# A change to a kernel

A Trainium2 kernel in raw Bass. Each change is traced through the code before it is run; then its result is given, and at the end why.

## The inputs

The reference program's inputs, by name, type and shape:

~~~text
x: float32 [8, 256, 128]
ctx_1024: float32 [8, 256, 128]
L0_attn_W_qkv: float32 [384, 128]
L0_attn_b_qkv: float32 [384]
L0_attn_W_out: float32 [128, 128]
L0_attn_b_out: float32 [128]
L0_xattn_Wq: float32 [128, 128]
L0_xattn_bq: float32 [128]
L0_xattn_Wk: float32 [128, 128]
L0_xattn_bk: float32 [128]
L0_xattn_Wv: float32 [128, 128]
L0_xattn_bv: float32 [128]
L0_ffn_scores: float32 [512, 8]
L0_ffn_expert_weights: float32 [512, 2]
L0_ffn_top_experts: int32 [512, 2]
L0_ffn_w1: float32 [128, 1024]
L0_ffn_w2: float32 [1024, 128]
L1_attn_W_qkv: float32 [384, 128]
L1_attn_b_qkv: float32 [384]
L1_xattn_Wq: float32 [128, 128]
L1_xattn_bq: float32 [128]
L1_xattn_Wk: float32 [128, 128]
L1_xattn_bk: float32 [128]
L1_xattn_Wv: float32 [128, 128]
L1_xattn_bv: float32 [128]
L1_xattn_Wo: float32 [128, 128]
L1_xattn_bo: float32 [128]
L1_ffn_routing_token: float32 [128]
L1_ffn_gamma_l: float32 [128]
L1_ffn_w1_l: float32 [64, 128]
L1_ffn_b1_l: float32 [64]
L1_ffn_w2_l: float32 [128, 64]
L1_ffn_b2_l: float32 [128]
L1_ffn_gamma_h: float32 [128]
L1_ffn_w1_h: float32 [512, 128]
L1_ffn_b1_h: float32 [512]
L1_ffn_w2_h: float32 [128, 512]
L1_ffn_b2_h: float32 [128]
~~~

## The kernel

This version passes the check below. Parts that the changes do not touch are left out, as marked.

~~~python
import concourse.bass as bass
from concourse import mybir
from contextlib import ExitStack
import numpy as np
fp32 = mybir.dt.float32
bf16 = mybir.dt.bfloat16
int32 = mybir.dt.int32
ALU = mybir.AluOpType
ACT = mybir.ActivationFunctionType
AX = mybir.AxisListType
B, S, D = 8, 256, 128
P = 128
NT = S // P
H, DH = 16, 8
G = 4
NG = H // G
EPS = 1e-5
L = 4
FT = 4
NF = 8
NC = 5
KEFF = 144.0
TOPK = 128
NEVER = -3e38
TOP_HALVES_AHEAD = (3, 1)
BLOCKS = (25, 24)
LEVEL0 = 62.0
SHIFT_AT = (2, 4)
TOP = 80.0
LN2 = float(np.log(2.0))
KV_AT = {-2: (8, 14), -1: (0, 2, 4, 10, 12, 14)}
FIRST = (0, B)
UP_AT = (2, 5, 8, 12, 14)
AHEAD = 2
AHEAD_C = 3
SELF = (0, 2)
def build(nc, t):
    ctx = ExitStack()
    with ctx:
        def sb(name, shape, dt=fp32):
            return ctx.enter_context(nc.sbuf_tensor(name + "_sb", shape, dt))
        def ps(name, shape, dt=fp32):
            return ctx.enter_context(nc.psum_tensor(name, shape, dt))
        def sem(name):
            return ctx.enter_context(nc.semaphore(name))
# ... lines 46 to 61 left out
        parts = sb("parts", [P, 2, 2, 3, S], bf16)
        stack = sb("stack", [P, 3, 2, H, S], bf16)
        v_aug = sb("v_aug", [P, 4, NT, H, 32])
        negmax = sb("negmax", [P, 2, NT, H], bf16)
        maxrow = sb("maxrow", [DH, 2, 2, S], bf16)
        probT = sb("probT", [P, 8, NT, S])
        uT = sb("uT", [P, 2, NG, S])
# ... lines 69 to 90 left out
        f_wsum = sb("f_wsum", [P, FT])
        route = sb("route", [P, D])
        s_tok = sb("s_tok", [P, B, NT])
        z = sb("z", [P, 2, NT, D])
        z_stats = sb("z_stats", [P, 2, NT, 6])
        z_mv = sb("z_mv", [P, B, NT, 2])
        z_rstd = sb("z_rstd", [P, B, NT])
        s_junk = sb("s_junk", [P, D])
        rnorm = sb("rnorm", [P, B, NT])
        xr = sb("xr", [P, 2, NT, D])
        xrT = sb("xrT", [P, B * S])
        d_w1 = sb("d_w1", [P, NC, P])
        d_b1 = sb("d_b1", [P, NC])
        d_w2 = sb("d_w2", [P, NC, D])
        d_b2 = sb("d_b2", [P, 2, D])
        gamma = sb("gamma", [P, 2])
        stack_free = stack[:, :, :, :, :].rearrange("p s a h n -> p (s a h n)").bitcast(fp32)
        d_hT = stack_free[:, 0:8 * NC * P].rearrange("p (u f q) -> p u f q", u=2, f=NC)
        heavy = stack_free[:, 8 * NC * P:8 * NC * P + B * S].rearrange("p (t d) -> p t d", d=D)
        rows_free = iter(range(8 * NC * P + B * S, 3 * H * S, S))
        def row():
            first = next(rows_free)
            return stack_free[0:B, first:first + S]
        s_row = row()
        shifted = row()
        e_row = row()
        k_inv = sb("k_inv", [B, S])
        min_junk = row()
        level = sb("level", [B, 2])
        exponent = sb("exponent", [B, 1], int32)
        expo_f = sb("expo_f", [B, 1])
        shift = sb("shift", [B, 1])
        ones = sb("ones", [B, S])
        at_one = row()
        n_at_one = sb("n_at_one", [B, 1])
        place = row()
        highest = row()
        inv_level = sb("inv_level", [B, 1])
        score = row()
        work = [row(), row()]
        top8 = sb("top8", [B, 8])
        weight = row()
        w_tok = sb("w_tok", [P, NT, B])
        s1_ps = [ps(f"s1_ps{i}", [P, NT, S]) for i in range(2)]
        s2_ps = [ps(f"s2_ps{i}", [P, NT, S]) for i in range(2)]
        pv_ps = [ps(f"pv_ps{i}", [P, 2, S]) for i in range(2)]
        prep_ps = ps("prep_ps", [P, 2, S])
        out_ps = ps("out_ps", [P, 512])
        prep_bf = prep_ps[:, :, :].bitcast(bf16)
        scratch = [nc.dram_tensor(f"scratch{i}", [2, 3, DH, H, S], bf16).ap() for i in range(2)]
        x_in = [sem(f"x_in{i}") for i in range(4)]
        w_in, w_cross_in, w_rest_in = sem("w_in"), sem("w_cross_in"), sem("w_rest_in")
        ctx_in = [sem(f"ctx_in{i}") for i in range(2)]
        kv_psum, kv_copied, v_ctx_ready = sem("kv_psum"), sem("kv_copied"), sem("v_ctx_ready")
        fill_ready = sem("fill_ready")
        filled = [sem(f"filled{i}") for i in range(3)]
        v_aug_ready, pool_const = sem("v_aug_ready"), sem("pool_const")
        stats_ready, mv_ready, rstd_step, rstd_ready, xn_ready = (
            sem("stats_ready"), sem("mv_ready"), sem("rstd_step"), sem("rstd_ready"), sem("xn_ready"))
        xnT_psum, xnT_ready, qk_psum, qk_ready = sem("xnT_psum"), sem("xnT_ready"), sem("qk_psum"), sem("qk_ready")
        part1_ready, rest_ready, parts_ready = sem("part1_ready"), sem("rest_ready"), sem("parts_ready")
        v_psum, v_ready = sem("v_psum"), sem("v_ready")
        scratch_in = [sem(f"scratch_in{i}") for i in range(2)]
        stacked = [sem(f"stacked{i}") for i in range(3)]
        s1_psum, max_ready, maxT_psum, maxT_ready = sem("s1_psum"), sem("max_ready"), sem("maxT_psum"), sem("maxT_ready")
        max_in = [[sem(f"max_in{i}{hf}") for hf in range(2)] for i in range(3)]
        s2_psum, exp_ready, pv_psum, uT_ready = sem("s2_psum"), sem("exp_ready"), sem("pv_psum"), sem("uT_ready")
        u_psum, inv_ready, o_ready = sem("u_psum"), sem("inv_ready"), sem("o_ready")
        oT_psum, oT_ready, y_psum = sem("oT_psum"), sem("oT_ready"), sem("y_psum")
        biased, x_ready = sem("biased"), sem("x_ready")
        causal_step = sem("causal_step")
        sc_psum, mask_step, negmax1_ready, bias_ready, prob_ready = (
            sem("sc_psum"), sem("mask_step"), sem("negmax1_ready"), sem("bias_ready"), sem("prob_ready"))
        probT_psum, probT_ready, o1_psum, inv1_ready, x_mid = (
            sem("probT_psum"), sem("probT_ready"), sem("o1_psum"), sem("inv1_ready"), sem("x_mid"))
        f_in, f_stats_ready, f_mv_ready, f_rstd_ready, f_xn_ready = (
            sem("f_in"), sem("f_stats_ready"), sem("f_mv_ready"), sem("f_rstd_ready"), sem("f_xn_ready"))
        f_xnT_psum, f_xnT_ready, f_h_psum, f_h_ready, f_y_psum, f_wsum_ready, f_x = (
            sem("f_xnT_psum"), sem("f_xnT_ready"), sem("f_h_psum"), sem("f_h_ready"), sem("f_y_psum"), sem("f_wsum_ready"), sem("f_x"))
        d_in, d_folded, s_tok_ready, z_stats_ready, z_mv_ready, z_ready, rn_step, rn_ready = (
            sem("d_in"), sem("d_folded"), sem("s_tok_ready"), sem("z_stats_ready"), sem("z_mv_ready"), sem("z_ready"), sem("rn_step"), sem("rn_ready"))
        xr_ready, xrT_psum, xrT_ready, light_bias = sem("xr_ready"), sem("xrT_psum"), sem("xrT_ready"), sem("light_bias")
        d_h_psum, d_h_ready, d_y_psum, light_done, heavy_copied, heavy_ready = (
            sem("d_h_psum"), sem("d_h_ready"), sem("d_y_psum"), sem("light_done"), sem("heavy_copied"), sem("heavy_ready"))
        shift_step, top_step, pick_step, score_step = sem("shift_step"), sem("top_step"), sem("pick_step"), sem("score_step")
        s_row_psum, s_row_ready, chain, shifted_ready, e_ready = (
            sem("s_row_psum"), sem("s_row_ready"), sem("chain"), sem("shifted_ready"), sem("e_ready"))
        weight_ready, w_psum, w_ready, x_final = (
            sem("weight_ready"), sem("w_psum"), sem("w_ready"), sem("x_final"))
        out_done = [sem(f"out_done{i}") for i in range(4)]
        block = ctx.enter_context(nc.Block())
        MANY = (0, B)
        def has(n, lo):
            return lo <= n < lo + B
        def prepared(i, lo):
            if lo == 0 and i + 3 < B + AHEAD:
                return i + 3
            if lo == B and lo + AHEAD_C <= i + 3 < lo + B:
                return item(i + 3)
            return None
        def v_count(n):
            return n + 1 if n < B else max(B, n + 1 - B)
        def in_middle(n):
            return B + AHEAD <= n < 3 * B + AHEAD_C
        def ahead(i, d):
            return [n for n in (i + d, i + d + 1) if n - i == d + (n >= 3 * B) and in_middle(n)]
        FFN_STEP = B + 5
        def at(lo, first, second):
            return second if lo else first
        def steps_of(lo):
            return range(-3, B) if lo == 0 else range(B - 1, 2 * B + 2)
        def item(m):
            return m if m < B else m + 2 * B
        def batch(n):
            return n % B if n < 2 * B else (n + FT // NT) % B
        def tiles(n):
            return slice(NT * batch(n), NT * batch(n) + NT)
        def last_tiles(b):
            return tiles(3 * B + b)
        def many(n):
            return n if n < B else n - 2 * B
        out_ps2 = out_ps[:, :].rearrange("p (t q) -> p t q", q=S)
        def up_bank(c):
            return (s1_ps if c < NC else s2_ps)[c % 2][:, :, :].rearrange("p t q -> p (t q)")
        def heavy_bank(b):
            return s1_ps[b % 2][:, 0, :].rearrange("p (t d) -> p t d", d=D)
        def light_bank(b):
            return (prep_ps, out_ps2)[b % 2][:, 0, :].rearrange("p (t d) -> p t d", d=D)
        def split(eng, m):
            n, u = m, m % 2
            eng.wait_ge(part1_ready, n + 1)
            eng.tensor_tensor(rest[:, :, :], qkf[:, u], parts[:, u, :, 0, :], ALU.subtract).then_inc(rest_ready, 1)
            eng.tensor_tensor(parts[:, u, :, 1, :], qkf[:, u], parts[:, u, :, 0, :], ALU.subtract).then_inc(rest_ready, 1)
            eng.wait_ge(rest_ready, 2 * n + 2)
            eng.tensor_tensor(parts[:, u, :, 2, :], rest[:, :, :], parts[:, u, :, 1, :], ALU.subtract).then_inc(parts_ready, 1)
            eng.wait_ge(parts_ready, n + 1)
        @block.sync
        def _(sp):
            def load_x(c):
                tiles = slice(4 * c, 4 * c + 4)
                sp.dma_start(x_all[:, tiles, :], t["x"].rearrange("b (t p) d -> p (b t) d", p=P)[:, tiles, :]).then_inc(x_in[c], 16)
            load_x(0)
            sp.dma_start(w_att[:, 0:1, :, :], t["w_att"][0:1].rearrange("l w p d -> p l w d")).then_inc(w_in, 16)
            sp.dma_start(b_qk[:, :, :], t["b_qk"]).then_inc(w_in, 16)
            sp.dma_start(b_vo[:, :, :, :].rearrange("p l w d -> p (l w d)"), t["b_vo"].rearrange("l w d -> (l w d)").partition_broadcast(P)).then_inc(w_in, 16)
            def fill_stack(s3):
                sp.dma_start(stack[6 * DH:96, s3].rearrange("p a h n -> p (a h) n"),
                             fill[6 * DH:96, :].unsqueeze(1).broadcast_to([96 - 6 * DH, 2 * H, S])).then_inc(filled[s3], 16)
                sp.dma_start(stack[96:97, s3, 1], fill[96:97, :].unsqueeze(1).broadcast_to([1, H, S])).then_inc(filled[s3], 16)
            sp.wait_ge(fill_ready, 2)
            fill_stack(0)
            load_x(1)
            sp.dma_start(w_att[:, 1:2, :, :], t["w_att"][1:2].rearrange("l w p d -> p l w d")).then_inc(w_cross_in, 16)
            def load_ctx(part):
                half = slice(part * B * S // 2, (part + 1) * B * S // 2)
                sp.dma_start(ctxT[:, half], t["ctxT"][:, half]).then_inc(ctx_in[part], 16)
            load_ctx(0)
            def load_for_later(i):
                if i == -2:
                    load_ctx(1)
                if i in (-2, -1):
                    fill_stack(i + 3)
                    load_x(i + 4)
                if i == 0:
                    sp.dma_start(w_att[:, 2:L, :, :], t["w_att"][2:L].rearrange("l w p d -> p l w d")).then_inc(w_rest_in, 16)
                if i == 3:
                    sp.dma_start(f_w1[:, :, :], t["f_w1"]).then_inc(f_in, 16)
                    sp.dma_start(f_ew[:, :, :], t["f_ew"]).then_inc(f_in, 16)
                if i == 4:
                    sp.dma_start(f_w2[:, :, :], t["f_w2"]).then_inc(f_in, 16)
                if i == 5:
                    for dst, name in ((d_w1[:, :, :], "d_w1"), (d_b1[:, :], "d_b1"), (gamma[:, :], "gamma")):
                        sp.dma_start(dst, t[name]).then_inc(d_in, 16)
                if i == 6:
                    sp.dma_start(d_w2[:, :, :], t["d_w2"]).then_inc(d_in, 16)
                    sp.dma_start(d_b2[:, :, :].rearrange("p l d -> p (l d)"), t["d_b2"].rearrange("l d -> (l d)").partition_broadcast(P)).then_inc(d_in, 16)
                    sp.dma_start(route[:, :], t["route"].partition_broadcast(P)).then_inc(d_in, 16)
            def bounce(n):
                u, s3 = n % 2, n % 3
                sp.wait_ge(parts_ready, n + 1)
                if n >= 2:
                    sp.wait_ge(stacked[(n - 2) % 3], 96 * ((n - 2) // 3 + 1))
                sp.dma_start(scratch[u].rearrange("a j d h n -> (d h) (a j) n"),
                             parts[:, u].rearrange("p a j n -> p (a j) n")).then_inc(scratch_in[u], 16)
            def load_stack(n):
                u, s3 = n % 2, n % 3
                sp.wait_ge(scratch_in[u], 16 * (n // 2 + 1))
                if n >= 3:
                    sp.wait_ge(s2_psum, H * (n - 2))
                for r, m, j in ((0, 3, 0), (3, 2, 1), (5, 1, 2)):
                    sp.dma_start(stack[DH * r:DH * (r + m), s3, 1], scratch[u][1, 0:m].rearrange("j d h n -> (j d) h n")
                                 ).then_inc(stacked[s3], 16)
                    sp.dma_start(stack[DH * r:DH * (r + m), s3, 0].rearrange("p h n -> p (h n)"),
                                 scratch[u][0, j:j + 1].rearrange("j d h n -> j d (h n)").broadcast_to([m, DH, H * S])
                                 ).then_inc(stacked[s3], 16)
            def place_max(n, hf):
                u, s3 = n % 2, n % 3
                sp.wait_ge(maxT_ready, 2 * n + hf + 1)
                sp.dma_start(stack[96:97, s3, 0, 8 * hf:8 * hf + 8, :],
                             maxrow[:, u, hf, :]).then_inc(max_in[s3][hf], 16)
            for lo in MANY:
                for i in range(lo - 3, lo + B):
                    if has(i + 2, lo):
                        load_stack(i + 2)
                    if has(i, lo):
                        place_max(i, 1)
                    if lo == 0:
                        load_for_later(i)
                    if has(i + 1, lo):
                        place_max(i + 1, 0)
                    if has(i + 3, lo):
                        bounce(i + 3)
            for c in range(4):
                sp.wait_ge(x_final, 4 * c + 4)
                two = slice(last_tiles(2 * c).start, last_tiles(2 * c + 1).stop)
                sp.dma_start(t["out"].rearrange("b (t p) d -> p (b t) d", p=P)[:, two, :], x_all[:, two, :]).then_inc(out_done[c], 16)
            for c in range(4):
                sp.wait_ge(out_done[c], 16)
        @block.gpsimd
        def _(pool):
            pool.memset(ident[:, :], 0.0).then_inc(pool_const, 1)
            pool.memset(minus_half[:, :], -0.5).then_inc(pool_const, 1)
            pool.wait_ge(pool_const, 2)
            pool.affine_select(out=ident[:, :], in_=ident[:, :], compare_op=ALU.not_equal, fill=1.0, base=0,
                               pattern=[[-1, P]], channel_multiplier=1).then_inc(pool_const, 1)
            pool.wait_ge(pool_const, 3)
            pool.tensor_copy(ident_bf[:, :], ident[:, :]).then_inc(pool_const, 1)
            pool.memset(causal[:, :], 0.0).then_inc(causal_step, 1)
            pool.wait_ge(causal_step, 1)
            pool.affine_select(out=causal[:, :], in_=causal[:, :], compare_op=ALU.is_ge, fill=-1e30, base=0,
                               pattern=[[-1, P]], channel_multiplier=1).then_inc(causal_step, 1)
            def rstd_step_(n):
                u = n % 2
                pool.wait_ge(mv_ready, NT * (n + 1))
                pool.tensor_scalar(rstd[:, u, :], mv[:, u, :, 1], EPS, None, ALU.add).then_inc(rstd_step, 1)
                pool.wait_ge(rstd_step, n + 1)
                pool.tensor_tensor(rstd[:, u, :], rstd[:, u, :], minus_half[:, 0:NT], ALU.pow).then_inc(rstd_ready, 1)
            def add_bias(m):
                n = item(m)
                l = n // B
                if m == 0:
                    pool.wait_ge(w_in, 48)
                pool.wait_ge(xn_ready, n + 1)
                x2 = x_all[:, tiles(n), :]
                pool.tensor_tensor(x2, x2, b_vo[:, l, 1:2, :].broadcast_to([P, NT, D]), ALU.add).then_inc(biased, 1)
            def v_ctx_bias(b):
                pool.wait_ge(kv_copied, 2 * b + 2)
                pool.tensor_tensor(v_ctx[:, b], v_ctx[:, b], b_vo[:, 1, 0:1, :].broadcast_to([P, NT, D]), ALU.add).then_inc(v_ctx_ready, 1)
            def z_norms(b):
                if b == 0:
                    pool.wait_ge(d_in, 96)
                pool.wait_ge(z_mv_ready, NT * (b + 1))
                rs, rn, var = z_rstd[:, b, :], rnorm[:, b, :], z_mv[:, b, :, 1]
                pool.tensor_scalar(rs, var, EPS, None, ALU.add).then_inc(rn_step, 1)
                pool.wait_ge(rn_step, 5 * b + 1)
                pool.tensor_tensor(rs, rs, minus_half[:, 0:NT], ALU.pow).then_inc(rn_step, 1)
                pool.wait_ge(rn_step, 5 * b + 2)
                pool.tensor_tensor(rn, var, rs, ALU.mult).then_inc(rn_step, 1)
                pool.wait_ge(rn_step, 5 * b + 3)
                pool.tensor_tensor(rn, rn, rs, ALU.mult).then_inc(rn_step, 1)
                pool.wait_ge(rn_step, 5 * b + 4)
                pool.tensor_scalar(rn, rn, float(D), 1e-24, ALU.mult, ALU.max).then_inc(rn_step, 1)
                pool.wait_ge(rn_step, 5 * b + 5)
                pool.tensor_tensor(rn, rn, minus_half[:, 0:NT], ALU.pow).then_inc(rn_ready, 1)
                pool.wait_ge(z_ready, b + 1)
                x2 = x_all[:, last_tiles(b), :]
                pool.tensor_tensor(x2, x2, d_b2[:, 1:2, :].broadcast_to([P, NT, D]), ALU.add).then_inc(light_bias, 1)
            def f_rstd_step():
                pool.wait_ge(f_mv_ready, FT)
                pool.tensor_scalar(f_rstd[:, :], f_mv[:, :, 1], EPS, None, ALU.add).then_inc(f_rstd_ready, 1)
                pool.wait_ge(f_rstd_ready, 1)
                pool.tensor_tensor(f_rstd[:, :], f_rstd[:, :], minus_half[:, :], ALU.pow).then_inc(f_rstd_ready, 1)
            for lo in MANY:
                if lo == B:
                    for n in range(B, 3 * B + AHEAD_C):
                        rstd_step_(n)
                        if n == B + 6:
                            f_rstd_step()
                for n in range(lo, lo + B):
                    if n < B or n >= B + AHEAD_C:
                        rstd_step_(item(n))
                    add_bias(n)
                    if lo == B and n >= lo + 5:
                        z_norms(n - lo - 5)
                    if n not in FIRST:
                        split(pool, n)
                    if lo == 0 and B // 2 > n - 3 >= 0:
                        v_ctx_bias(2 * (n - 3))
                        v_ctx_bias(2 * (n - 3) + 1)
            for b in range(3, B):
                z_norms(b)
            for b in range(B):
                pool.wait_ge(heavy_copied, b + 1)
                h2 = heavy[:, NT * b:NT * b + NT, :]
                pool.tensor_tensor(h2, h2, d_b2[:, 0:1, :].broadcast_to([P, NT, D]), ALU.add).then_inc(heavy_ready, 1)
        @block.scalar
        def _(act):
            def exps(n, h):
                c = H * n + h
                act.wait_ge(s2_psum, c + 1)
                if c >= 8:
                    act.wait_ge(pv_psum, c // G - 1)
                act.activation(probT[:, c % 8], s2_ps[c % 2][:, :, :], ACT.Exp, scale=DH ** -0.5).then_inc(exp_ready, 1)
            def xnT_copy(n):
                bank = pv_ps[0] if in_middle(n) else prep_ps
                act.wait_ge(xnT_psum, n + 1)
                if n >= 2:
                    if (n - 2) // B == 1:
                        act.wait_ge(qk_psum, n - 1)
                    else:
                        act.wait_ge(v_psum, v_count(n - 2))
                act.activation(xnT[:, n % 2, :], bank[:, 0, :], ACT.Copy).then_inc(xnT_ready, 1)
            def qk_copy(n):
                act.wait_ge(qk_psum, n + 1)
                if n >= 2:
                    if B <= n - 2 < 3 * B:
                        act.wait_ge(sc_psum, n - 2 - B + 1)
                    else:
                        act.wait_ge(parts_ready, many(n - 2) + 1)
                if n == 0:
                    act.wait_ge(w_in, 48)
                for a in range(1 if n // B == 1 else 2):
                    act.activation(qkf[:, n % 2, a, :], prep_ps[:, a, :], ACT.Identity,
                                   bias=b_qk[:, n // B, a:a + 1]).then_inc(qk_ready, 2 if n // B == 1 else 1)
            def kv_copy(b):
                act.wait_ge(kv_psum, b + 1)
                act.activation(k_ctx[:, S * b:S * b + S], s2_ps[b % 2][:, 0, :], ACT.Identity,
                               bias=b_qk[:, 1, 1:2]).then_inc(kv_copied, 1)
                act.activation(v_ctx[:, b].rearrange("p t d -> p (t d)"), s2_ps[b % 2][:, 1, :], ACT.Copy).then_inc(kv_copied, 1)
            def max_copy(n, hf):
                act.wait_ge(maxT_psum, 2 * n + hf + 1)
                if n >= 2:
                    act.wait_ge(max_in[(n - 2) % 3][hf], 16 * ((n - 2) // 3 + 1))
                act.activation(maxrow[:, n % 2, hf, :], prep_bf[0:8, 0, 0:S], ACT.Copy).then_inc(maxT_ready, 1)
            def u_copy(n, gb):
                act.wait_ge(pv_psum, NG * n + 2 * gb + 2)
                if n >= 2:
                    act.wait_ge(u_psum, 2 * (n - 1))
                act.activation(uT[:, n % 2, 2 * gb:2 * gb + 2, :], pv_ps[gb][:, :, :], ACT.Copy).then_inc(uT_ready, 1)
            def xrT_copy(b):
                act.wait_ge(xrT_psum, b + 1)
                act.activation(xrT[:, S * b:S * b + S], prep_ps[:, 0, :], ACT.Copy).then_inc(xrT_ready, 1)
            def hidden(q, f):
                c = NC * q + f
                act.wait_ge(d_h_psum, c + 1)
                if q >= 2:
                    act.wait_ge(d_y_psum, 4 * (q - 1))
                act.activation(d_hT[:, q % 2, f, :], up_bank(c), ACT.Gelu, bias=d_b1[:, f:f + 1]).then_inc(d_h_ready, 1)
            def oT_copy(n):
                act.wait_ge(oT_psum, n + 1)
                if n >= 2:
                    act.wait_ge(y_psum, n - 1)
                act.activation(oT[:, n % 2, :], out_ps[:, 0:S], ACT.Copy).then_inc(oT_ready, 1)
            def softmax_exps(n):
                r = n - B
                act.wait_ge(bias_ready, r + 1)
                if r >= 2:
                    act.wait_ge(probT_psum, r - 1)
                for k in range(NT):
                    w = P if n >= 2 * B and k == 0 else S
                    act.activation(prob[:, r % 2, k, 0:w], s1_ps[r % 2][:, k, 0:w], ACT.Exp, bias=negbias[:, r % 2, k:k + 1],
                                   scale=D ** -0.5, accum_out=den[:, r % 2, k:k + 1]).then_inc(prob_ready, 1)
            def probT_copy(n):
                r = n - B
                w = 3 * P if n >= 2 * B else 4 * P
                act.wait_ge(probT_psum, r + 1)
                if r >= 2:
                    act.wait_ge(o1_psum, r - 1)
                act.activation(probT1[:, r % 2, 0:w], s2_ps[r % 2][:, :, :].rearrange("p t q -> p (t q)")[:, 0:w],
                               ACT.Copy).then_inc(probT_ready, 1)
            def f_xnT_copy():
                act.wait_ge(f_xnT_psum, 1)
                act.activation(f_xnT[:, :], prep_ps[:, :, :].rearrange("p t q -> p (t q)"), ACT.Copy).then_inc(f_xnT_ready, 1)
            def expert_gelus(first, end):
                for f in range(first, end):
                    act.wait_ge(f_h_psum, f + 1)
                    act.activation(f_hT[:, f, :], s2_ps[f % 2][:, :, :].rearrange("p t q -> p (t q)"),
                                   ACT.Gelu_apprx_tanh).then_inc(f_h_ready, 1)
            for lo in MANY:
                if lo == B:
                    for i in range(B, 3 * B + 1):
                        expert = i == FFN_STEP
                        if expert:
                            probT_copy(i - 1)
                            softmax_exps(i)
                            f_xnT_copy()
                            expert_gelus(0, 4)
                            for n in ahead(i, 1):
                                qk_copy(n)
                            expert_gelus(4, 6)
                            for n in ahead(i, 2):
                                xnT_copy(n)
                            expert_gelus(6, NF)
                        else:
                            if B <= i - 1 < 3 * B:
                                probT_copy(i - 1)
                            if i == B:
                                u_copy(B - 1, 1)
                            for n in ahead(i, 1):
                                qk_copy(n)
                            if i < 3 * B:
                                softmax_exps(i)
                            for n in ahead(i, 2):
                                xnT_copy(n)
                            if i == B:
                                oT_copy(B - 1)
                ups = 0
                kv_done = 0 if lo == 0 else B
                for i in steps_of(lo):
                    x = prepared(i, lo)
                    for h in range(H):
                        if has(i, lo):
                            exps(i, h)
                        if i == 2 * B and h in UP_AT:
                            if ups == 0:
                                act.wait_ge(d_in, 96)
                                act.wait_ge(s2_psum, 2 * H * B)
                            hidden(0, ups)
                            ups += 1
                        if h == 3 and has(i, lo):
                            max_copy(i, 1)
                        if h == 1 and has(i - 1, lo):
                            u_copy(i - 1, 1)
                        if h == 3 and x is not None:
                            xnT_copy(x)
                        if h in KV_AT.get(i, ()):
                            kv_copy(kv_done)
                            kv_done += 1
                        if h == 7 and x is not None:
                            qk_copy(x)
                        if h == 13 and has(i, lo):
                            u_copy(i, 0)
                        if h == 11 and has(i + 1, lo):
                            max_copy(i + 1, 0)
                        if h == 11 and has(i - 1, lo):
                            oT_copy(i - 1)
                        if h == 0 and lo == B and has(i - 3, lo):
                            xrT_copy(i - 3 - B)
            def shift_exp(j):
                act.wait_ge(shifted_ready, j + 1)
                act.activation(e_row[:, :], shifted[:, :], ACT.Exp).then_inc(e_ready, 1)
            def branch_copies(q):
                for b in (2 * q, 2 * q + 1):
                    act.wait_ge(d_y_psum, 2 * b + 1)
                    act.activation(heavy[:, NT * b:NT * b + NT, :], heavy_bank(b), ACT.Copy).then_inc(heavy_copied, 1)
                    act.wait_ge(d_y_psum, 2 * b + 2)
                    act.activation(x_all[:, last_tiles(b), :], light_bank(b), ACT.Copy).then_inc(light_done, 1)
            for q in range(4):
                for f in range(NC):
                    if (q, f) == SHIFT_AT:
                        shift_exp(1)
                    if q >= 1:
                        hidden(q, f)
                if q == 0:
                    xrT_copy(B - 1)
                    shift_exp(0)
                if q >= 1:
                    branch_copies(q - 1)
            branch_copies(3)
        @block.vector
        def _(dve):
            dve.memset(fill[0:96, :], 0.0).then_inc(fill_ready, 1)
            dve.memset(fill[96:97, :], 1.0).then_inc(fill_ready, 1)
            def prepare_v_aug(slots, count):
                dve.memset(v_aug[:, slots].rearrange("p s t h d -> p (s t h d)"), 0.0).then_inc(v_aug_ready, 1)
                dve.wait_ge(v_aug_ready, count + 1)
                dve.memset(v_aug[:, slots, :, :, DH:DH + 1].rearrange("p s t h d -> p (s t h) d"), 1.0).then_inc(v_aug_ready, 1)
            prepare_v_aug(slice(0, 2), 0)
            def ln_stats(n):
                u, l = n % 2, n // B
                if l == 0 and n % 2 == 0:
                    dve.wait_ge(x_in[n // 2], 16)
                if l == 1:
                    dve.wait_ge(x_ready, n - B + 1)
                if l == 2:
                    dve.wait_ge(x_mid, batch(n) + 1)
                    if batch(n) < FT // NT:
                        dve.wait_ge(f_x, FT)
                if l == 3:
                    dve.wait_ge(x_mid, n - 2 * B + 1)
                for k in range(NT):
                    dve.bn_stats(stats[:, u, k, :], x_all[:, tiles(n).start + k, :]).then_inc(stats_ready, 1)
                for k in range(NT):
                    dve.wait_ge(stats_ready, NT * n + k + 1)
                    dve.bn_aggr(mv[:, u, k, :], stats[:, u, k, :]).then_inc(mv_ready, 1)
            def ln_apply(n):
                u = n % 2
                dve.wait_ge(rstd_ready, n + 1)
                if n >= 2:
                    dve.wait_ge(xnT_psum, n - 1)
                for k in range(NT):
                    i = dve.tensor_scalar(xn[:, u, k, :], x_all[:, tiles(n).start + k, :], mv[:, u, k, 0:1], rstd[:, u, k:k + 1],
                                          ALU.subtract, ALU.mult)
                    if k == NT - 1:
                        i.then_inc(xn_ready, 1)
            def part1(m):
                u = m % 2
                dve.wait_ge(qk_ready, 2 * item(m) + 2)
                if m >= 2:
                    dve.wait_ge(scratch_in[u], 16 * (m // 2))
                dve.tensor_copy(parts[:, u, :, 0, :], qkf[:, u]).then_inc(part1_ready, 1)
                if m in FIRST:
                    split(dve, m)
# ... lines 594 to 608 left out
            def row_max(n, h):
                c = H * n + h
                dve.wait_ge(s1_psum, c + 1)
                if h == 0 and n >= 2:
                    dve.wait_ge(maxT_psum, 2 * (n - 1))
                dve.tensor_reduce(negmax[:, n % 2, :, h], s1_ps[c % 2][:, :, :], axis=AX.X, op=ALU.max,
                                  negate=True).then_inc(max_ready, 1)
            def normalise(n, k):
                u = n % 2
                dve.wait_ge(u_psum, 2 * n + k + 1)
                if n >= 2 and k == 0:
                    dve.wait_ge(oT_psum, n - 1)
                u4 = out_ps[:, :].rearrange("p (h d) -> p h d", d=32)
                dve.reciprocal(den_inv[:, k, :], u4[:, :, DH]).then_inc(inv_ready, 1)
                dve.wait_ge(inv_ready, 2 * n + k + 1)
                dve.tensor_tensor(o_tok[:, u, k, :].rearrange("p (h d) -> p h d", d=DH), u4[:, :, 0:DH],
                                  den_inv[:, k, :].unsqueeze(2).broadcast_to([P, H, DH]), ALU.mult).then_inc(o_ready, 1)
            def residual(n):
                dve.wait_ge(y_psum, n + 1)
                dve.wait_ge(biased, n + 1)
                x2 = x_all[:, tiles(item(n)), :]
                dve.tensor_tensor(x2, out_ps[:, 0:S].rearrange("p (t d) -> p t d", d=D), x2, ALU.add).then_inc(x_ready, 1)
            def v_copy_one(n):
                r = n - B
                dve.wait_ge(v_psum, v_count(n))
                if r >= 2:
                    dve.wait_ge(o1_psum, r - 1)
                bank = pv_ps[1] if in_middle(n) else prep_ps
                dve.tensor_tensor(v_one[:, r % 2], bank[:, 0, :].rearrange("p (t d) -> p t d", d=D),
                                  b_vo[:, n // B, 0:1, :].broadcast_to([P, NT, D]), ALU.add).then_inc(v_ready, 1)
# ... lines 639 to 670 left out
            def f_norm_stats():
                dve.wait_ge(x_mid, FT // NT)
                for k in range(FT):
                    dve.bn_stats(f_stats[:, k, :], x_all[:, k, :]).then_inc(f_stats_ready, 1)
                dve.wait_ge(f_stats_ready, FT)
                for k in range(FT):
                    dve.bn_aggr(f_mv[:, k, :], f_stats[:, k, :]).then_inc(f_mv_ready, 1)
            def f_apply():
                dve.wait_ge(f_rstd_ready, 2)
                for k in range(FT):
                    dve.tensor_scalar(f_xn[:, k, :], x_all[:, k, :], f_mv[:, k, 0:1], f_rstd[:, k:k + 1],
                                      ALU.subtract, ALU.mult).then_inc(f_xn_ready, 1)
                dve.wait_ge(f_in, 48)
                dve.tensor_tensor(f_wsum[:, :], f_ew[:, :, 0], f_ew[:, :, 1], ALU.add).then_inc(f_wsum_ready, 1)
            def f_residual(k):
                if k == 0:
                    dve.wait_ge(f_wsum_ready, 1)
                dve.wait_ge(f_y_psum, k + 1)
                dve.scalar_tensor_tensor(out=x_all[:, k, :], in0=out_ps[:, S:S + D], scalar=f_wsum[:, k:k + 1],
                                         in1=x_all[:, k, :], op0=ALU.mult, op1=ALU.add).then_inc(f_x, 1)
            def z_norm_stats(b):
                dve.wait_ge(x_ready, B + b + 1)
                for k in range(NT):
                    dve.bn_stats(z_stats[:, b % 2, k, :], x_all[:, last_tiles(b).start + k, :]).then_inc(z_stats_ready, 1)
                for k in range(NT):
                    dve.wait_ge(z_stats_ready, NT * b + k + 1)
                    dve.bn_aggr(z_mv[:, b, k, :], z_stats[:, b % 2, k, :]).then_inc(z_mv_ready, 1)
            def z_apply(b):
                dve.wait_ge(rn_step, 5 * b + 2)
                for k in range(NT):
                    i = dve.tensor_scalar(z[:, b % 2, k, :], x_all[:, last_tiles(b).start + k, :], z_mv[:, b, k, 0:1], z_rstd[:, b, k:k + 1],
                                          ALU.subtract, ALU.mult)
                i.then_inc(z_ready, 1)
# ... lines 704 to 719 left out
            def fold_gamma():
                dve.wait_ge(d_in, 96)
                dve.tensor_scalar(d_w1[:, 0:NC - 1, :], d_w1[:, 0:NC - 1, :], gamma[:, 0:1], D ** 0.5, ALU.mult, ALU.mult).then_inc(d_folded, 1)
                dve.tensor_scalar(d_w1[:, NC - 1, :], d_w1[:, NC - 1, :], gamma[:, 1:2], D ** 0.5, ALU.mult, ALU.mult).then_inc(d_folded, 1)
                dve.memset(ones[:, :], 1.0).then_inc(s_row_ready, 1)
                dve.memset(k_inv[:, :], 1.0 / KEFF).then_inc(s_row_ready, 1)
                dve.memset(level[:, 0:1], S / KEFF * float(np.exp(LEVEL0))).then_inc(chain, 1)
            for lo in MANY:
# ... lines 728 to 756 left out
                for i in steps_of(lo):
                    x = prepared(i, lo)
                    for h in range(H):
                        ln = x if lo else i + 3
                        if h == at(lo, 0, 1) and ln is not None:
                            ln_stats(ln)
                        if has(i + 1, lo):
                            row_max(i + 1, h)
                        if h == 2 and ln is not None:
                            ln_apply(ln)
                        if h == 3 and i == -3:
                            prepare_v_aug(slice(2, 4), 2)
                        if h == 4 and has(i - 1, lo):
                            normalise(i - 1, 0)
                        if h == 7 and has(i - 1, lo):
                            normalise(i - 1, 1)
                        if h == at(lo, 9, 8) and x is not None and has(i + 3, lo):
                            part1(i + 3)
                        if h == 14 and x is not None:
                            if has(i + 3, lo):
                                v_copy(i + 3)
                        if h == 15 and has(i - 1, lo):
                            residual(i - 1)
                        if lo == B and has(i - 2, lo):
                            if h == 3:
                                z_norm_stats(i - 2 - B)
# ... lines 783 to 793 left out
            def reshift():
                dve.tensor_scalar(shifted[:, :], s_row[:, :], shift[:, 0:1], TOP, ALU.subtract, ALU.min).then_inc(shifted_ready, 1)
            def top_half(m):
                r = m // 2
                src = s_row[:, :] if r == 0 else work[(r - 1) % 2][:, :]
                if m >= 1:
                    dve.wait_ge(top_step, m)
                if m % 2 == 0:
                    dve.max(out=top8[:, :], in_=src).then_inc(top_step, 1)
                else:
                    dve.match_replace(out=work[r % 2][:, :], in_to_replace=top8[:, :], in_values=src,
                                      imm_value=NEVER).then_inc(top_step, 1)
# ... lines 806 to 876 left out
        def _(pe):
            pe.wait_ge(pool_const, 4)
            def xn_transpose(n):
                u = n % 2
                bank = pv_ps[0] if in_middle(n) else prep_ps
                pe.wait_ge(xn_ready, n + 1)
                for k in range(NT):
                    i = pe.transpose(bank[:, 0, k * P:(k + 1) * P], xn[:, u, k, :], ident[:, :])
                i.then_inc(xnT_psum, 1)
# ... lines 886 to 909 left out
            def v_project(n):
                u, l = n % 2, n // B
                bank = pv_ps[1] if in_middle(n) else prep_ps
                for k in range(NT):
                    src = xnT[:, u, k * P:(k + 1) * P] if l in SELF else ctxT[:, S * batch(n) + k * P:S * batch(n) + (k + 1) * P]
                    i = pe.matmul(bank[:, 0, k * D:(k + 1) * D], src, w_att[:, l, 2, :], start=True, stop=True)
                i.then_inc(v_psum, 1)
            def scores_for_max(n, h):
                c, s3 = H * n + h, n % 3
                if h == 0:
                    pe.wait_ge(stacked[s3], 96 * (n // 3 + 1))
                    if n < 3:
                        pe.wait_ge(filled[s3], 32)
                if c >= 2:
                    pe.wait_ge(max_ready, c - 1)
                for k in range(NT):
                    i = pe.matmul(s1_ps[c % 2][:, k, :], stack[0:96, s3, 0, h, k * P:(k + 1) * P], stack[0:96, s3, 1, h, :],
                                  start=True, stop=True)
                i.then_inc(s1_psum, 1)
            def max_transpose(n, hf):
                pe.wait_ge(max_ready, H * n + 8 * hf + 8)
                for k in range(NT):
                    i = pe.transpose(prep_bf[0:8, 0, k * P:(k + 1) * P], negmax[:, n % 2, k, 8 * hf:8 * hf + 8], ident_bf[:, :])
                i.then_inc(maxT_psum, 1)
            def scores(n, h):
                c, s3 = H * n + h, n % 3
                if h % 8 == 0:
                    pe.wait_ge(max_in[s3][h // 8], 16 * (n // 3 + 1))
                if c >= 2:
                    pe.wait_ge(exp_ready, c - 1)
                for k in range(NT):
                    i = pe.matmul(s2_ps[c % 2][:, k, :], stack[0:97, s3, 1, h, k * P:(k + 1) * P], stack[0:97, s3, 0, h, :],
                                  start=True, stop=True)
                i.then_inc(s2_psum, 1)
# ... lines 944 to 954 left out
            def u_transpose(n, k):
                if k == 0:
                    pe.wait_ge(uT_ready, 2 * n + 2)
                    if n >= 1:
                        pe.wait_ge(x_ready, n)
                else:
                    pe.wait_ge(o_ready, 2 * n + 1)
                for g in range(NG):
                    i = pe.transpose(out_ps[:, g * P:(g + 1) * P], uT[:, n % 2, g, k * P:(k + 1) * P], ident[:, :])
                i.then_inc(u_psum, 1)
            def o_transpose(n):
                pe.wait_ge(o_ready, 2 * n + 2)
                for k in range(NT):
                    i = pe.transpose(out_ps[:, k * P:(k + 1) * P], o_tok[:, n % 2, k, :], ident[:, :])
                i.then_inc(oT_psum, 1)
            def xr_transpose(b):
                pe.wait_ge(xr_ready, b + 1)
                for k in range(NT):
                    i = pe.transpose(prep_ps[:, 0, k * P:(k + 1) * P], xr[:, b % 2, k, :], ident[:, :])
                i.then_inc(xrT_psum, 1)
            def out_project(n):
                pe.wait_ge(oT_ready, n + 1)
                for k in range(NT):
                    i = pe.matmul(out_ps[:, k * D:(k + 1) * D], oT[:, n % 2, k * P:(k + 1) * P], w_att[:, item(n) // B, 3, :],
                                  start=True, stop=True)
                i.then_inc(y_psum, 1)
            def up(q, chunks=range(NC)):
                for f in chunks:
                    c = NC * q + f
                    if c >= 2:
                        pe.wait_ge(d_h_ready, c - 1)
                    pe.matmul(up_bank(c), d_w1[:, f, :], xrT[:, 2 * S * q:2 * S * (q + 1)],
                              start=True, stop=True).then_inc(d_h_psum, 1)
            def scores_one(n):
                r, u = n - B, n % 2
                pe.wait_ge(qk_ready, 2 * n + 2)
                if r >= 2:
                    pe.wait_ge(prob_ready, NT * (r - 1))
                for k in range(NT):
                    w = P if n >= 2 * B and k == 0 else S
                    keys = k_ctx[:, S * batch(n):S * batch(n) + S] if n < 2 * B else qkf[:, u, 1, 0:w]
                    i = pe.matmul(s1_ps[r % 2][:, k, 0:w], qkf[:, u, 0, k * P:(k + 1) * P], keys, start=True, stop=True)
                i.then_inc(sc_psum, 1)
            def prob_tiles(n):
                tiles = [(0, 0), (1, 0), (1, 1)] if n >= 2 * B else [(0, 0), (1, 0), (1, 1), (0, 1)]
                return [(q, k, c * P) for c, (q, k) in enumerate(tiles)]
            def prob_transpose(n):
                r = n - B
                pe.wait_ge(prob_ready, NT * (r + 1))
                if r >= 2:
                    pe.wait_ge(probT_ready, r - 1)
                bank = s2_ps[r % 2][:, :, :].rearrange("p t q -> p (t q)")
                for q, k, c in prob_tiles(n):
                    i = pe.transpose(bank[:, c:c + P], prob[:, r % 2, q, k * P:(k + 1) * P], ident[:, :])
                i.then_inc(probT_psum, 1)
# ... lines 1010 to 1026 left out
            def expert_transpose():
                pe.wait_ge(f_xn_ready, FT)
                pe.wait_ge(qk_ready, 2 * (FFN_STEP + 1))
                for k in range(FT):
                    i = pe.transpose(prep_ps[:, k // 2, (k % 2) * P:(k % 2 + 1) * P], f_xn[:, k, :], ident[:, :])
                i.then_inc(f_xnT_psum, 1)
                pe.wait_ge(f_xnT_ready, 1)
                pe.wait_ge(f_in, 48)
                pe.wait_ge(probT_ready, FFN_STEP - B)
            def expert_up(f):
                if f >= 2:
                    pe.wait_ge(f_h_ready, f - 1)
                pe.matmul(s2_ps[f % 2][:, :, :].rearrange("p t q -> p (t q)"), f_w1[:, f, :], f_xnT[:, :],
                          start=True, stop=True).then_inc(f_h_psum, 1)
            def expert_down(k, n):
                pe.wait_ge(x_mid, n - B)
                if k >= 1:
                    pe.wait_ge(f_x, k)
                for f in range(NF):
                    i = pe.matmul(out_ps[:, S:S + D], f_hT[:, f, k * P:(k + 1) * P], f_w2[:, f, :],
                                  start=(f == 0), stop=(f == NF - 1))
                i.then_inc(f_y_psum, 1)
            for lo in MANY:
# ... lines 1050 to 1102 left out
                ups = 0
                prep_free = (qk_ready, 2 * (3 * B + AHEAD_C)) if lo else None
                kv_done = 0 if lo == 0 else B
                for i in steps_of(lo):
                    x = prepared(i, lo)
                    if i == B:
                        pe.wait_ge(probT_ready, 2 * B)
                        pe.wait_ge(xnT_ready, 3 * B + AHEAD_C)
                        pe.wait_ge(v_ready, v_count(3 * B + AHEAD_C - 1))
                        pe.wait_ge(x_mid, 2 * B)
                    if x == B:
                        pe.wait_ge(w_rest_in, 16)
                    for h in range(H):
                        if (i, h) == (0, 0):
                            pe.wait_ge(kv_copied, 2 * B)
                        if has(i, lo):
                            scores(i, h)
                        if has(i + 1, lo):
                            scores_for_max(i + 1, h)
                        if i == 2 * B and h in UP_AT:
# ... lines 1123 to 1127 left out
                            ups += 1
                        if h == 1 and has(i - 1, lo):
                            weighted_sum(i - 1, 3)
                        if h == 3 and has(i, lo):
                            if prep_free:
                                pe.wait_ge(*prep_free)
                            max_transpose(i, 1)
                            prep_free = (maxT_ready, 2 * i + 2)
                        if h == 3 and has(i - 1, lo):
                            u_transpose(i - 1, 0)
                        if h == 4 and x is not None:
# ... lines 1139 to 1141 left out
                            prep_free = (xnT_ready, x + 1)
                        if h % G == 1 and h >= G and has(i, lo):
                            weighted_sum(i, h // G - 1)
                        if h == 6 and has(i - 1, lo):
                            u_transpose(i - 1, 1)
                        if h == 7 and x is not None:
                            qk_project(x)
                            prep_free = (qk_ready, 2 * (x + 1))
                        if h == 11 and has(i - 1, lo):
                            o_transpose(i - 1)
                        if h == 10 and has(i + 1, lo):
                            if prep_free:
                                pe.wait_ge(*prep_free)
                            max_transpose(i + 1, 0)
                            prep_free = (maxT_ready, 2 * (i + 1) + 1)
                        if h in KV_AT.get(i, ()):
                            kv_project(kv_done)
                            kv_done += 1
                        if h == 14 and x is not None and x // B != 1:
# ... lines 1161 to 1163 left out
                            prep_free = (v_ready, v_count(x))
                        if h == 15 and has(i - 1, lo):
                            out_project(i - 1)
                        if h == 15 and lo == B and has(i - 2, lo) and i - 2 < lo + B - 1:
                            if prep_free:
                                pe.wait_ge(*prep_free)
# ... lines 1170 to 1172 left out
            pe.wait_ge(v_ready, v_count(4 * B - 1))
            pe.wait_ge(maxT_ready, 4 * B)
            pe.wait_ge(max_ready, 2 * H * B)
            pe.wait_ge(exp_ready, 2 * H * B)
            pe.wait_ge(uT_ready, 4 * B)
            def weight_transpose():
                pe.wait_ge(weight_ready, 1)
                for k in range(NT):
                    i = pe.transpose(pv_ps[1][:, 0, k * B:(k + 1) * B], weight[:, k * P:(k + 1) * P], ident[0:B, 0:B])
                i.then_inc(w_psum, 1)
# ... lines 1183 to 1216 left out
def laid_out(i):
    def pad(a, axis):
        return np.concatenate([a, np.zeros(a.shape[:axis] + (P - a.shape[axis],) + a.shape[axis + 1:], a.dtype)], axis)
# ... lines 1220 to 1224 left out
    w3, b3 = i["L1_attn_W_qkv"].T, i["L1_attn_b_qkv"]
    out["w_att"] = np.stack([
        np.stack([wqkv[:, 0:D][:, perm], wqkv[:, D:2 * D][:, perm], wqkv[:, 2 * D:], i["L0_attn_W_out"].T]),
        np.stack([i["L0_xattn_Wq"], i["L0_xattn_Wk"], i["L0_xattn_Wv"], none]),
        np.stack([w3[:, 0:D], w3[:, D:2 * D], w3[:, 2 * D:], none]),
        np.stack([i["L1_xattn_Wq"][:, perm], i["L1_xattn_Wk"][:, perm], i["L1_xattn_Wv"], i["L1_xattn_Wo"]])])
    out["b_qk"] = np.stack([np.stack([bqkv[0:D][perm], bqkv[D:2 * D][perm]], -1),
                            np.stack([i["L0_xattn_bq"], i["L0_xattn_bk"]], -1),
                            np.stack([b3[0:D], b3[D:2 * D]], -1),
                            np.stack([i["L1_xattn_bq"][perm], i["L1_xattn_bk"][perm]], -1)], 1)
    out["b_vo"] = np.stack([np.stack([bqkv[2 * D:], i["L0_attn_b_out"]]), np.stack([i["L0_xattn_bv"], nob]),
                            np.stack([b3[2 * D:], nob]), np.stack([i["L1_xattn_bv"], i["L1_xattn_bo"]])])
    out["f_w1"] = i["L0_ffn_w1"].reshape(D, NF, P)
    out["f_w2"] = i["L0_ffn_w2"].reshape(NF, P, D).transpose(1, 0, 2)
# ... lines 1239 to 1241 left out
    out["d_b1"] = np.concatenate([i["L1_ffn_b1_h"], pad(i["L1_ffn_b1_l"], 0)]).reshape(NC, P).T
    out["d_b2"] = np.stack([i["L1_ffn_b2_h"], i["L1_ffn_b2_l"]])
    out["gamma"] = np.stack([i["L1_ffn_gamma_h"], i["L1_ffn_gamma_l"]], -1)
    out["route"] = i["L1_ffn_routing_token"]
    return {k: np.ascontiguousarray(v) for k, v in out.items()}
def kernel(**inputs):
    import concourse.bacc as bacc
    from concourse.bass_utils import run_bass_kernel_spmd
    arrays = laid_out({k: np.asarray(v) for k, v in inputs.items()})
    nc = bacc.Bacc("TRN2", target_bir_lowering=False, num_devices=1)
    dram = {k: nc.dram_tensor(k, a.shape, mybir.dt.from_np(a.dtype), kind="ExternalInput").ap() for k, a in arrays.items()}
    dram["out"] = nc.dram_tensor("out", (B, S, D), fp32, kind="ExternalOutput").ap()
    build(nc, dram)
    r = run_bass_kernel_spmd(nc, [arrays], core_ids=[0])
    return r.results[0]["out"]
~~~

## The check

Each version is built for the chip and then run in the instruction-level simulator with its race detector on. The run must end, and the outputs must be finite and agree with the reference within bounds. A version can fail by a data race, a semaphore race, a deadlock, NaN or inf, wrong values, a read of memory that it has not written, or a refusal by the build. The simulator fills memory that was never written with NaN and refuses most reads of bytes that still belong to an earlier tile. The race detector takes semaphore waits and drains, with what follows from them, as order. Queue order serves between TensorE's matmuls and transposes, except in the row-tile case below; on another engine it does not order a compute instruction's write after an earlier compute instruction's read, whatever the distance. It also counts as data races, when nothing orders them, two engines on one PSUM bank and 32-partition quadrant, reads included; two matmuls from different row tiles of one tiling mode into one bank and quadrant; and two Pool instructions in which different Q7 cores both read or both write the same 16 partitions, the cores being counted from each operand's start partition. A wait on an engine's compute instruction covers its earlier compute instructions. Most reads of SBUF or PSUM bytes last written under another tensor's name are refused, padding included.

## Change 1, to the kernel above

~~~diff
--- before.py
+++ after.py
@@ -283,21 +283,12 @@
                     sp.dma_start(stack[DH * r:DH * (r + m), s3, 0].rearrange("p h n -> p (h n)"),
                                  scratch[u][0, j:j + 1].rearrange("j d h n -> j d (h n)").broadcast_to([m, DH, H * S])
                                  ).then_inc(stacked[s3], 16)
-            def place_max(n, hf):
-                u, s3 = n % 2, n % 3
-                sp.wait_ge(maxT_ready, 2 * n + hf + 1)
-                sp.dma_start(stack[96:97, s3, 0, 8 * hf:8 * hf + 8, :],
-                             maxrow[:, u, hf, :]).then_inc(max_in[s3][hf], 16)
             for lo in MANY:
                 for i in range(lo - 3, lo + B):
                     if has(i + 2, lo):
                         load_stack(i + 2)
-                    if has(i, lo):
-                        place_max(i, 1)
                     if lo == 0:
                         load_for_later(i)
-                    if has(i + 1, lo):
-                        place_max(i + 1, 0)
                     if has(i + 3, lo):
                         bounce(i + 3)
             for c in range(4):
@@ -355,6 +346,11 @@
                 pool.wait_ge(z_ready, b + 1)
                 x2 = x_all[:, last_tiles(b), :]
                 pool.tensor_tensor(x2, x2, d_b2[:, 1:2, :].broadcast_to([P, NT, D]), ALU.add).then_inc(light_bias, 1)
+            def place_max(n, hf):
+                u, s3 = n % 2, n % 3
+                pool.wait_ge(maxT_ready, 2 * n + hf + 1)
+                pool.dma_start(stack[96:97, s3, 0, 8 * hf:8 * hf + 8, :],
+                             maxrow[:, u, hf, :]).then_inc(max_in[s3][hf], 16)
             def f_rstd_step():
                 pool.wait_ge(f_mv_ready, FT)
                 pool.tensor_scalar(f_rstd[:, :], f_mv[:, :, 1], EPS, None, ALU.add).then_inc(f_rstd_ready, 1)
@@ -372,12 +368,22 @@
                     add_bias(n)
                     if lo == B and n >= lo + 5:
                         z_norms(n - lo - 5)
+                    if has(n - 3, lo):
+                        place_max(n - 3, 1)
                     if n not in FIRST:
                         split(pool, n)
+                    if has(n - 2, lo):
+                        place_max(n - 2, 0)
                     if lo == 0 and B // 2 > n - 3 >= 0:
                         v_ctx_bias(2 * (n - 3))
                         v_ctx_bias(2 * (n - 3) + 1)
-            for b in range(3, B):
+                for n in range(lo + B - 3, lo + B):
+                    if lo == B:
+                        z_norms(n - lo - 2)
+                    place_max(n, 1)
+                    if has(n + 1, lo):
+                        place_max(n + 1, 0)
+            for b in range(6, B):
                 z_norms(b)
             for b in range(B):
                 pool.wait_ge(heavy_copied, b + 1)
~~~

### Trace

1. Hunks in order.
   - Sync: `place_max` and both its calls go. Sync keeps `load_stack`, `load_for_later` and `bounce`.
   - Pool: `place_max` is defined with `pool.wait_ge(maxT_ready, 2 * n + hf + 1)` and a `pool.dma_start` from `maxrow[:, u, hf, :]` to partition 96 of `stack`, incrementing `max_in[s3][hf]` by 16.
   - Pool main loop: `place_max(n - 3, 1)` goes before `split(pool, n)`, and `place_max(n - 2, 0)` after it.
   - Pool tail, once per `lo`: `n` runs over `lo + B - 3 .. lo + B - 1` with `z_norms(n - lo - 2)` (only `lo == B`), `place_max(n, 1)` and `place_max(n + 1, 0)`. The final `z_norms` loop starts at 6.

2. Is the new DMA legal? Source and destination are both bf16 in SBUF, so nothing is cast. The source is `[8, 256]`, the destination one partition by 8 by 256, the same shapes as before. The Trainium skill lets GpSimd issue plain DMAs through the software generator. It closes on legality.

3. Is every half still placed once?
   - `lo = 0`, loop: n=2 gives (0,0); n=3 gives (0,1) and (1,0); n=7 gives (4,1) and (5,0).
   - Tail n=5: (5,1), (6,0). n=6: (6,1), (7,0). n=7: (7,1), and `has(8, 0)` is false.
   - `lo = 8`: n=10 gives (8,0), n=15 gives (12,1) and (13,0), and the tail ends with (15,1).
   All 32 are there in ascending order, so the `max_in` counts of 16 per use hold.

4. Is every `z_norms` still called once and in order? In the loop, n=13,14,15 give b=0,1,2. The tail gives 13-8-2=3, 4, 5. The last loop gives 6, 7. The set is complete, as `rn_step` thresholds of `5 * b + ...` need.

5. Can the DMA overwrite row 96 while an earlier item reads it? `place_max(3, 0)` writes slot 0, last read by `scores(0, 15)`. Its wait for `maxT_ready` 7 follows ScalarE's copy of `max_transpose(3, 0)`, which PE issues in step 2 at h=10, long after `scores(0, 15)` in step 0. Matmuls start and complete in program order, so the read is over. That access is ordered.

6. Does the new Pool order suit the early steps? Step i of the other engines prepares item i+3.
   - Pool at n=2: `rstd_step_(2)`, `add_bias(2)`, `split(2)`, then a wait for `maxT_ready` 1. That comes from `max_copy(0, 0)` at step -1, h=11, and DVE has passed `ln_apply(2)` and `part1(2)` in that step.
   - Pool at n=3 (step 0): `rstd_step_(3)` and `add_bias(3)` serve `ln_apply(3)` at h=2; `place_max(0, 1)` needs `max_copy(0, 1)` at h=3; `split(3)` follows `part1(3)` at h=9; `place_max(1, 0)` needs h=11. `scores(0, 8)` waits on the half placed at h=3.
   The order matches in the loop.

7. The last trip of the loop, n=7 (step 4): `rstd_step_(7)`, `place_max(4, 1)`, `split(7)`, `place_max(5, 0)`. Same pattern, and `scores(5, 0)` gets its maxima. After it `rstd_ready` has had 8 increments.

8. The tail is different: what needs Pool's statistics during steps 5, 6 and 7? DVE has `ln = x if lo else i + 3`, so step 5 of the first pass takes ln = 8. It runs `ln_stats(8)` at h=0 (`at(0, 0, 1)` is 0) and `ln_apply(8)` at h=2, whose first line is `dve.wait_ge(rstd_ready, n + 1)`, a wait for 9. `rstd_ready` is raised only by Pool's `rstd_step_`. `rstd_step_(8)` stands in the `if lo == B:` prelude `for n in range(B, 3 * B + AHEAD_C)`. Before the change Pool reached it directly after the work of n=7. Now it is behind the whole tail of `lo = 0`.

9. Does the tail's first call pass? `place_max(5, 1)` waits for `maxT_ready` 12. `max_transpose(5, 1)` needs `max_ready` 16*5+16 = 96, finished in step 4. PE reaches it at h=3 of step 5 after `scores_for_max(6, 3)`, with c=99, waiting for `max_ready` 98. DVE does `row_max(6, 0)`, `(6, 1)` and `(6, 2)` before `ln_apply(8)`, because `row_max` precedes the `h == 2` test. That gives 99, so the printed order lets this call pass.

10. The second call, `place_max(6, 0)`, waits for `maxT_ready` 2*6+0+1 = 13. That is `max_copy(6, 0)`, which waits for `max_transpose(6, 0)`, whose line is `pe.wait_ge(max_ready, H * n + 8 * hf + 8)`: 96+8 = 104. Increment 104 is `row_max(6, 7)`, at h=7 of DVE's step 5, behind `ln_apply(8)` at h=2 on the same in-order queue. DVE stands at `max_ready` 99.

11. Can anything break the ring? Pool waits for 13 and holds back `rstd_step_(8)`; DVE waits for `rstd_ready` 9 and holds back `row_max(6, 3)` to `(6, 7)`; PE halts no later than `scores_for_max(6, 5)`, c=101, which needs `max_ready` 100; ScalarE halts for lack of PE's products. `maxT_ready` is raised only in `max_copy`, and its count cannot reach 13 otherwise. The left-out DVE lines stand before the step loop or in other helpers, and the printed order inside the step puts `ln_apply` ahead of `row_max(6, 3)`. The ring is closed by waits alone, so timing does not matter.

12. Remaining places, briefly. At `lo = 8` the tail delays only `z_norms` 3 to 5 and has no later `rstd_step_` behind it; it is never reached. The bodies of `qk_project`, `v_copy`, `weighted_sum` and `kv_project` are wholly or partly left out, and the ring does not use them.

13. Weighing: the DMA, the slot reuse, the counts and the `z_norms` ranges hold. The one fault is certain on every schedule: in step 5 of the first pass Pool waits at `place_max(6, 0)` for maxima that DVE can only produce after Pool's `rstd_step_(8)`. No race or unwritten read was found before it. The forecast is a deadlock.

Verdict before the run: it deadlocks (chance of passing: 3 in 100).

### Result

The version deadlocked.

~~~text
DeadlockException: Deadlock detected!
simulate(): machine quiescent with 17 timeline(s) still parked — deadlock:
  Core 0: DVE waits for PL, PL waits for ACT, ACT waits for PE, PE waits for DVE.
  Core 0: DVE is stuck at I-2602 (EventSemaphore, just before kernel.py:588): rstd_ready (Sem121) is 8 and must be >= 9. PL I-419 (TensorTensor, kernel.py:318) would add 1, but comes 5 instructions after I-409, where PL is stuck; 23 more instructions would add to it.
  Core 0: PL is stuck at I-409 (DMACopy, kernel.py:352): maxT_ready (Sem140) is 12 and must be >= 13. ACT I-1158 (Activation, kernel.py:430) would add 1, but comes 21 instructions after I-1127, where ACT is stuck; 19 more instructions would add to it.
  Core 0: ACT is stuck at I-1127 (EventSemaphore, just before kernel.py:408): xnT_psum (Sem123) is 8 and must be >= 9. PE I-5049 (Matmult, kernel.py:890) would add 1, but comes 1 instru
~~~

## Trying a fix

Steps 8 to 11 found it: DVE's `rstd_ready` 8 against 9 is `ln_apply(8)`; Pool's `maxT_ready` 12 against 13 is `place_max(6, 0)`. Steps 5 to 7 need `rstd_step_` 8 to 10. `z_norms` ahead of `place_max` likely risks another ring.

~~~diff
--- before.py
+++ after.py
@@ -359,5 +359,5 @@
             for lo in MANY:
                 if lo == B:
-                    for n in range(B, 3 * B + AHEAD_C):
+                    for n in range(B + 3, 3 * B + AHEAD_C):
                         rstd_step_(n)
                         if n == B + 6:
@@ -367,8 +367,8 @@
                         rstd_step_(item(n))
                     add_bias(n)
+                    if has(n - 3, lo):
+                        place_max(n - 3, 1)
                     if lo == B and n >= lo + 5:
                         z_norms(n - lo - 5)
-                    if has(n - 3, lo):
-                        place_max(n - 3, 1)
                     if n not in FIRST:
                         split(pool, n)
@@ -379,7 +379,9 @@
                         v_ctx_bias(2 * (n - 3) + 1)
                 for n in range(lo + B - 3, lo + B):
+                    if lo == 0:
+                        rstd_step_(n + 3)
+                    place_max(n, 1)
                     if lo == B:
                         z_norms(n - lo - 2)
-                    place_max(n, 1)
                     if has(n + 1, lo):
                         place_max(n + 1, 0)
~~~

Each first-pass tail step now gives `rstd_step_(n + 3)` before its maxima, as the loop does, and the prelude resumes at 11, so every count stays in order. In the second pass the half needed at h=8 no longer waits behind `z_ready`, wherever the left-out `z_apply` call stands in that step. The remaining risk is the left-out middle section and the second pass, which the failing run never reached; the printed waits favour a pass. Chance of passing: 82 in 100.

The patched version passed the check.

The patched version passes, though it was not run on a chip. `rstd_step_(n + 3)` and the prelude's `B + 3` cure the ring, and the `DMACopy` stays on Pool. "`z_norms` ahead of `place_max` likely risks another ring" guesses at the left-out `z_apply` calls. No printed run bears that out. The two moves of `z_norms` make the second pass's `z_norms` wait for a `place_max` first.

## Why change 1 failed

The deciding rule comes from the code and the message: a wait cannot be met when the awaited increment depends on work queued behind that wait on the same engine. In the passing kernel the same `maxT_ready` wait stood on the sync queue, so it did not stand in front of Pool's statistics. The Trainium skill's page on debugging hangs lists unsatisfiable waits as a cause, so a chip would hang too (not run).

The trace in hindsight. The forecast was right, and steps 8 to 10 decided it. Three side remarks are false, and none bears on the ring. Step 6 says that `add_bias(3)` serves `ln_apply(3)`, but `add_bias` waits for the `xn_ready` that `ln_apply(3)` raises; it serves `residual(3)` through `biased`. Step 11 puts all left-out DVE lines before the step loop or in other helpers, but lines 783 to 786 follow `z_norm_stats(i - 2 - B)` inside that loop. Step 12 says that the second-pass tail delays only `z_norms` 3 to 5, but `z_norms` 6 and 7 and the `heavy` bias additions stand behind it too.

Step 11 also left the PE link loose with "no later than `scores_for_max(6, 5)`" and said only that ScalarE lacks PE's products. The message names `xnT_psum`, on which ScalarE stops at `xnT_copy(8)`. PE's own wait is likely `xn_ready` in `xn_transpose(8)`. The `max_ready` shortfall of step 10 closes a second, equally valid ring.

The failing run settles that `place_max(5, 1)` passes. It did not reach the second-pass tail; the patched version ran through that tail with `z_norms` after `place_max(n, 1)`.

To carry over. When a wait moves onto another engine's in-order queue, list what that queue supplies after it, including work for the next phase, and check whether the awaited increment needs any of it, especially in the drain at the end of a software-pipelined loop.
